# A change to a kernel

A Trainium2 kernel in raw Bass. Each change is traced through the code before it is run; then its result is given, and at the end why.

## The inputs

From the reference program:

~~~python
kernel_name = 'mk_decoder_postln_d2_seqx_r8_3a38f2'
~~~

The reference program's inputs, by name, type and shape:

~~~text
x: float32 [16, 64, 512]
ctx_4096: float32 [16, 64, 512]
mask_1x1xSxS2_ff0: float32 [1, 1, 64, 64]
L0_attn_wq: float32 [4096, 512]
L0_attn_wk: float32 [1024, 512]
L0_attn_wv: float32 [1024, 512]
L0_attn_wo: float32 [512, 4096]
L0_xattn_Wq: float32 [512, 64]
L0_xattn_Wkv: float32 [1024, 64]
L0_xattn_Wout: float32 [64, 512]
L0_xattn_b_out: float32 [64]
L0_xattn_g: float32 [1, 64, 1]
L0_ffn_gate_q: int32 [1792, 512]
L0_ffn_gate_s: float32 [1792, 4]
L0_ffn_up_q: int32 [1792, 512]
L0_ffn_up_s: float32 [1792, 4]
L0_ffn_down_q: int32 [512, 1792]
L0_ffn_down_s: float32 [512, 14]
L1_attn_w_qkv: float32 [512, 6144]
L1_attn_w_o: float32 [4096, 512]
L1_xattn_q_proj_w: float32 [4096, 512]
L1_xattn_k_proj_w: float32 [1024, 512]
L1_xattn_v_proj_w: float32 [1024, 512]
L1_xattn_o_proj_w: float32 [512, 4096]
L1_xattn_q_norm_w: float32 [128]
L1_xattn_k_norm_w: float32 [128]
L1_ffn_W_base: float32 [512, 512]
L1_ffn_b_base: float32 [512]
L1_ffn_W_gate: float32 [8, 512]
L1_ffn_W_thr: float32 [512]
L1_ffn_b_thr: float32 [1]
L1_ffn_A_w: float32 [8, 16, 512]
L1_ffn_B_w: float32 [8, 512, 16]
~~~

## The kernel

This version passes the check below. Parts that the changes do not touch are left out, as marked.

~~~python
from contextlib import ExitStack
import concourse.bass as bass
from concourse import mybir
F32 = mybir.dt.float32
F32R = mybir.dt.float32r
I32 = mybir.dt.int32
ALU = mybir.AluOpType
ACT = mybir.ActivationFunctionType
AX_X = mybir.AxisListType.X
P = 128
B, S, DM = 16, 64, 512
TOK = B * S
NT = TOK // P
KT = DM // P
NKV, G, HD = 8, 4, 128
HALF = TOK // 2
# ... lines 17 to 19 left out
FI = 1792
FSTEP = 256
NF = FI // FSTEP
E_, R_ = 8, 16
GC = E_ * R_ + E_ + 2
NEG = -1.0e30
def wait(eng, sem, n):
    if isinstance(n, int) and n <= 0:
        return
    eng.wait_ge(sem, n)
def carry_waits(eng, waits_passed):
    eng.sem_inc(waits_passed, 1)
def units(rms):
# ... lines 33 to 79 left out
def program(nc, a):
    with ExitStack() as ctx:
# ... lines 82 to 86 left out
        xTh = keep("xTh", [P, KT, TOK], F32R)
        xTl = keep("xTl", [P, KT, TOK], F32R)
        cTh = keep("cTh", [P, KT, TOK], F32R)
        cTl = keep("cTl", [P, KT, TOK], F32R)
        ident = keep("ident", [P, P])
# ... lines 92 to 98 left out
        pb = [banks[:, i * 512:(i + 1) * 512] for i in range(8)]
# ... lines 100 to 103 left out
            def sb(name, shape, dt=F32):
                return sa.enter_context(nc.sbuf_tensor(name, shape, dt))
# ... lines 106 to 143 left out
            def sb(name, shape, dt=F32):
                return sx.enter_context(nc.sbuf_tensor(name, shape, dt))
# ... lines 146 to 182 left out
        with ExitStack() as sf:
            def sb(name, shape, dt=F32):
                return sf.enter_context(nc.sbuf_tensor(name, shape, dt))
            f_q = sb("f_q", [P, 3, 1024], I32)
            f_s = sb("f_s", [P, 3, 1024])
            f_sg = sb("f_sg", [P, 2, HALF])
            f_w = sb("f_w", [P, 3, 1024])
            f_wh = sb("f_wh", [P, 3, 1024], F32R)
            f_wl = sb("f_wl", [P, 3, 1024], F32R)
            f_it = sb("f_it", [P, 2, HALF])
# ... lines 193 to 198 stand in the diff
            NGW = KT * DM + KT * GC + DM
            GW = (NGW + 127) // 128 * 128
            g_raw = sb("g_raw", [P, GW])
            g_h = sb("g_h", [P, GW], F32R)
            g_l = sb("g_l", [P, GW], F32R)
            g_bb = sb("g_bb", [P, DM])
            g_bt = sb("g_bt", [P, 1])
            g_hid = sb("g_hid", [P, NT, E_ * R_])
            g_lg = sb("g_lg", [P, NT, E_ + 2])
# ... lines 208 to 220 left out
        def f32(ap):
            return ap.bitcast(F32)
# ... lines 223 to 227 left out
        def xtile(t):
            return X[:, t * DM:(t + 1) * DM] if isinstance(t, int) else X[:, bass.ds(t * DM, DM)]
        const_in = sem("const_in")
        const_set = sem("const_set")
        pool_passed = sem("pool_passed")
# ... lines 233 to 261 left out
        ld_o = [sem(f"ld_o{c}") for c in range(4)]
        ld_b = sem("ld_b")
        pt_in = [sem(f"pt_in{n}") for n in range(2)]
        pq_out = sem("pq_out")
        turned = nc.dram_tensor("turned", (2, P, 512), F32, kind="Internal").ap()
        xs = {n: sem("x_" + n) for n in (
            "w0", "w1", "w2", "wneg", "wsp", "wos", "woc", "u", "u_out", "bm", "bc", "cin", "ctin0", "ctin1", "xhi", "xsp", "chi",
            "csp", "k", "kneg", "kexp", "kt", "ekt", "g", "gt", "m", "krz", "mr", "q", "qmax", "qsub", "qexp",
# ... lines 270 to 275 stand in the diff
        def stage_end(name):
            return {"attn0": (A["x_added"], 64), "xattn0": (xs["xcp"], 8), "ffn0": (fs["add"], NF * NT),
                    "attn1": (A["x_added"], 128), "xattn1": (A["x_added"], 192)}[name]
        def dve_norm_stats(dve, name, t, src):
            n = 8 * LN_NORMS[name]
            nc.vector.bn_stats(st6[:, t, :], src).then_inc(ln_bn, 1)
            dve.wait_ge(ln_bn, 2 * (n + t) + 1)
            nc.vector.bn_aggr(mv[:, t, :], st6[:, t, :]).then_inc(ln_bn, 1)
            dve.wait_ge(ln_bn, 2 * (n + t) + 2)
            nc.vector.tensor_scalar(var_eps[:, t:t + 1], mv[:, t, 1:2], EPS, None, ALU.add).then_inc(ln_stat, 1)
# ... lines 286 to 290 left out
        def dve_normalise(dve, name, t, src, dst):
            dve.wait_ge(ln_rstd, 8 * LN_NORMS[name] + t + 1)
            nc.vector.tensor_scalar(dst, src, mv[:, t, 0:1], rstd[:, t:t + 1],
                                    ALU.subtract, ALU.mult).then_inc(ln_done, 1)
        def pe_transpose_tile(pe, name, t, bank, free):
# ... lines 296 to 298 left out
            for k in range(KT):
                last = nc.tensor.transpose(bank[:, k * P:(k + 1) * P], X[:, t * DM + k * P:t * DM + (k + 1) * P],
                                           ident[:, :])
            last.then_inc(xt_done, 1)
        def act_transpose_tile(act, name, t, bank):
            n = 8 * XT_NORMS[name]
            act.wait_ge(xt_done, n + t + 1)
            nc.scalar.activation(xTh[:, :, t * P:(t + 1) * P], bank[:, :].rearrange("p (k n) -> p k n", k=KT),
                                 ACT.Copy).then_inc(xt_hi, 1)
        def dve_transpose_tile(dve, name, t, bank):
            n = 8 * XT_NORMS[name]
            dve.wait_ge(xt_hi, n + t + 1)
            nc.vector.tensor_tensor(xTl[:, :, t * P:(t + 1) * P], bank[:, :].rearrange("p (k n) -> p k n", k=KT),
                                    f32(xTh[:, :, t * P:(t + 1) * P]), ALU.subtract).then_inc(xt_ready, 1)
        class Stage:
            def __init__(self, name, index, rms, before, w_in, w_out, bias_in, per_head_bias, scale):
                self.name, self.index, self.rms, self.before = name, index, rms, before
                self.w_in, self.w_out, self.bias_in = w_in, w_out, bias_in
                self.per_head_bias, self.scale = per_head_bias, scale
                self.units = units(rms)
# ... lines 319 to 325 left out
            def chunk_of(self, u):
                kind, g, _ = self.units[u]
# ... lines 328 to 334 left out
            def need(self, eng, name, n):
                if isinstance(n, int) and n <= 0:
# ... lines 337 to 347 left out
        def pt_wait(eng, st, i, pair, more):
            wait(eng, pt_in[pair % 2], 16 * (16 * st.index + 2 * i + pair // 2 + more))
        def late_bank(st, t):
            return pb[2 * (t % 2) + 2] if st.name == "attn1" else pb[t % 2]
        def input_quarter(n):
            half, k = n // 2, 2 * (n % 2)
            cols = slice(half * HALF, (half + 1) * HALF)
# ... lines 355 to 360 left out
        def sp_attention(sp, st):
# ... lines 362 to 390 left out
            elif st.before:
                sp.wait_ge(*stage_end(st.before))
            if st.name == "attn0":
                load_w(0, 0, 0)
                for n in range(4):
                    dst, src = input_quarter(n)
                    sp.dma_start(dst, src).then_inc(xr_in[n], 16)
                    if n == 1:
                        load_w(0, 1, 1)
                sp.dma_start(ident[:, :], a["ident"]).then_inc(const_in, 16)
# ... lines 401 to 412 left out
            def step(i, before, more):
                first, second = (1, 2) if st.rms else (0, 1)
                for c in range(5):
                    if more:
                        if c < 4:
                            st.need(sp, "wo_ready", 4 * (i - 1) + c + 1)
                        else:
                            st.need(sp, "w_ready", 6 * i + 6)
                        load_w(i + 1, c, c)
                    if before and c in (1, 3) and not st.rms:
                        move_out(i - 1, 2 + c // 2)
                    if before and c in (2, 4) and not st.rms:
                        move_in(i - 1, 1 + c // 2)
                if before and st.rms:
                    for pair in (2, 3):
                        move_out(i - 1, pair)
                        move_in(i - 1, pair)
                for c in range(4):
                    if more:
                        st.need(sp, "w_ready", 6 * (i + 1) + c + 1)
                    else:
                        st.need(sp, "wo_ready", 4 * (i - 1) + c + 1)
                    load_o(i, c, c)
                    if c in (second, second + 1):
                        move_in(i, c - second)
                    if c in (first, second):
                        move_out(i, c - first)
                if more:
                    load_bias(i + 1)
                    st.need(sp, "w_ready", 6 * (i + 1) + 5)
                    load_w(i + 1, 5, 4)
# ... lines 444 to 452 left out
        def pe_unit(pe, st, i, u):
# ... lines 454 to 463 left out
            if kind != "kv":
                cols = slice(n * HALF, (n + 1) * HALF)
# ... lines 466 to 477 left out
        def pe_attention(pe, st):
            def scores(i, pair):
# ... lines 480 to 483 left out
                for c in range(2):
                    for m in range(4):
                        col = pair * 2 * P + m * S
# ... lines 487 to 515 left out
            def probs_v(i, pair):
# ... lines 517 to 520 left out
                for t in range(2):
                    cols = slice(t * G * S, (t + 1) * G * S)
# ... lines 523 to 592 left out
        def act_attention(act, st):
            def unit(i, u):
# ... lines 595 to 611 left out
                if kind == "q":
                    nc.scalar.activation(q_sb[:, :, g * S:(g + 1) * S], bank[:, :].rearrange("p (c s) -> p c s", c=8),
                                         ACT.Copy).then_inc(A["q_free" if st.rms else "proj_free"], 1)
                else:
                    dst = k_sb[:, n * HALF:(n + 1) * HALF] if kind == "k" else \
                        vst[:, 4 * n:4 * n + 4, :].rearrange("p t d -> p (t d)")
                    nc.scalar.activation(dst, bank[:, :], ACT.Copy).then_inc(A["proj_free"], 1)
            def k_scale(i, n):
                st.need(act, "kt_done", 2 * i + n + 1)
                st.need(act, "kf_ready", 1)
                nc.scalar.activation(k_sb[:, n * HALF:(n + 1) * HALF], pb[3][:, :], ACT.Copy,
                                     scale=kfac[:, 0:1]).then_inc(A["kt_ready"], 1)
# ... lines 624 to 690 left out
        def dve_attention(dve, st):
# ... lines 692 to 803 left out
            def order(group):
                if st.rms:
                    return group
                both = []
# ... lines 808 to 875 left out
        def pool_attention(pool, st):
# ... lines 877 to 897 left out
            def step(i, before, more):
                if st.rms:
                    if before:
                        q_root(i - 1, 3)
                    for n in range(3):
                        k_root(i, n)
                    if before:
                        normalise(i - 1, 2)
                    if more:
                        pool_split_chunk(pool, st, i + 1, 0)
                        pool_split_chunk(pool, st, i + 1, 1)
                    split_v(i, 0)
                    k_root(i, 3)
                    if before:
                        normalise(i - 1, 3)
                    q_root(i, 0)
                    q_root(i, 1)
                    split_v(i, 1)
                    normalise(i, 0)
                    if more:
                        pool_split_chunk(pool, st, i + 1, 2)
                    normalise(i, 1)
                    if more:
                        pool_split_chunk(pool, st, i + 1, 3)
                    q_root(i, 2)
                    if more:
                        pool_split_chunk(pool, st, i + 1, 4)
                        pool_split_chunk(pool, st, i + 1, 5)
                else:
                    if before:
                        normalise(i - 1, 2)
                        normalise(i - 1, 3)
                    if more:
                        pool_split_chunk(pool, st, i + 1, 0)
                    normalise(i, 0)
                    if more:
                        pool_split_chunk(pool, st, i + 1, 1)
                    normalise(i, 1)
                    if more:
                        for c in range(2, 6):
                            pool_split_chunk(pool, st, i + 1, c)
# ... lines 939 to 1010 left out
        def x_run(eng, order, event, after=None):
# ... lines 1012 to 1027 left out
        def pe_xattn_setup(pe):
# ... lines 1029 to 1036 left out
            pe.wait_ge(xs["w2"], 32)
            pe.wait_ge(A["s_out"], 32)
            nc.tensor.matmul(pb[2][:, 0:1], x_blk[:, :], x_bg[:, 0:1], start=True, stop=True).then_inc(xs["bm"], 1)
        def pe_xattn(pe):
            pe.wait_ge(xs["wsp"], 1)
            pe.wait_ge(xs["u_out"], 1)
            def key_rows(s, q):
# ... lines 1044 to 1046 left out
                cols = slice(s * P, (s + 1) * P)
# ... lines 1048 to 1054 left out
            def query_rows(s, q):
# ... lines 1056 to 1061 left out
                cols = slice(s * P, (s + 1) * P)
# ... lines 1063 to 1069 left out
            def event(kind, u, q):
# ... lines 1071 to 1117 left out
                elif kind == "VAR":
                    wait(pe, xs["osq"], q + 1)
# ... lines 1120 to 1146 left out
        def act_xattn_setup(act, part):
            if part == 0:
                act.wait_ge(xs["w0"], 16)
                nc.scalar.activation(x_wraw[:, 1, :], x_wraw[:, 1, :], ACT.Copy, scale=-1.0).then_inc(xs["wneg"], 1)
                act.wait_ge(xs["wneg"], 1)
                nc.scalar.activation(x_wh[:, :, :], x_wraw[:, :, :], ACT.Copy).then_inc(xs["chi"], 1)
# ... lines 1153 to 1159 left out
            act.wait_ge(xs["cin"], 16)
            nc.scalar.activation(x_ch[:, :], x_craw[:, :], ACT.Copy).then_inc(xs["chi"], 1)
            act.wait_ge(ln_done, 1)
            nc.scalar.activation(x_xh[:, :], xtile(0), ACT.Copy).then_inc(xs["xhi"], 1)
        def act_xattn(act):
            act.wait_ge(xs["bc"], 1)
            def event(kind, u, q):
                b, s = u % 2, u // 2
                if kind == "xhi" and not (isinstance(q, int) and q == 0):
                    wait(act, xs["q"], 8 * q)
                    nc.scalar.activation(x_xh[:, :], xtile(q), ACT.Copy).then_inc(xs["xhi"], 1)
# ... lines 1171 to 1180 left out
                elif kind == "kc":
                    wait(act, xs["kt"], 8 * q + u + 1)
                    wait(act, xs["g"], q)
                    nc.scalar.activation(x_ekT[:, b, :, s * P:(s + 1) * P],
                                         XB["kt"][:, :].rearrange("p (n d) -> p n d", n=4), ACT.Copy).then_inc(xs["ekt"], 1)
                elif kind == "qc":
                    wait(act, xs["qt"], 8 * q + u + 1)
                    wait(act, xs["out"], q)
                    nc.scalar.activation(x_q[:, b, :, s * P:(s + 1) * P],
                                         XB["qt"][:, :].rearrange("p (h n) -> p h n", h=4), ACT.Copy).then_inc(xs["qcp"], 1)
                elif kind == "gt":
                    wait(act, xs["g"], q + 1)
                    wait(act, xs["m"], 2 * q)
                    nc.scalar.activation(x_gt[:, :], XB["gm"][:, :], ACT.Copy).then_inc(xs["gt"], 1)
# ... lines 1195 to 1198 left out
                elif kind == "sq":
                    wait(act, xs["out"], q + 1)
                    wait(act, xs["var"], q)
                    nc.scalar.activation(x_sq[:, :], XB["out"][:, :], ACT.Square, bias=x_bc[:, 0:1]).then_inc(xs["osq"], 1)
                elif kind == "xh":
                    wait(act, xt_done, q + 1)
                    cols = slice(q * P, q * P + P) if isinstance(q, int) else bass.ds(q * P, P)
                    nc.scalar.activation(xTh[:, :, cols], XB["gm"][:, :].rearrange("p (k n) -> p k n", k=KT),
                                         ACT.Copy).then_inc(xt_hi, 1)
# ... lines 1208 to 1214 left out
        def dve_xattn_setup(dve, part):
            if part == 0:
                dve.wait_ge(xs["w1"], 32)
                nc.vector.tensor_reduce(x_wos[:, :], x_wo[:, :, :], AX_X, ALU.add).then_inc(xs["wos"], 1)
                dve.wait_ge(xs["wos"], 1)
                nc.vector.scalar_tensor_tensor(
                    x_woc[:, :, :], x_wos[:, :].rearrange("p (k o) -> p k o", o=1).to_broadcast([P, 4, S]), -1.0 / S,
                    x_wo[:, :, :], ALU.mult, ALU.add).then_inc(xs["woc"], 1)
                return
            dve.wait_ge(xs["bm"], 1)
            nc.vector.tensor_tensor(x_bc[:, :], x_bg[:, 0:1], pb[2][:, 0:1], ALU.subtract).then_inc(xs["bc"], 1)
        def dve_xattn(dve):
            def event(kind, u, q):
# ... lines 1228 to 1236 left out
                elif kind == "qs":
                    wait(dve, xs["qmax"], 4 * q + u + 1)
                    wait(dve, xs["qn"], 8 * q + 2 * u - 2)
                    nc.vector.tensor_tensor(
                        heads, x_q2, x_qmx[:, u % 2, :].rearrange("p (h o) -> p h o", o=1).to_broadcast([P, 2 * XH, XD]),
                        ALU.subtract).then_inc(xs["qsub"], 1)
                elif kind == "sm":
                    wait(dve, xs["qexp"], 4 * q + u + 1)
                    nc.vector.tensor_reduce(x_qs[:, u % 2, :], heads, AX_X, ALU.add).then_inc(xs["qsum"], 1)
# ... lines 1246 to 1263 left out
                elif kind == "ve":
                    wait(dve, xs["var"], q + 1)
                    wait(dve, xs["pw"], q)
                    nc.vector.tensor_scalar(x_ve[:, :], XB["out"][:, 0:8], EPS, None, ALU.add).then_inc(xs["ve"], 1)
                elif kind == "y":
                    wait(dve, xs["br"], q + 1)
                    wait(dve, xs["r"], q)
                    nc.vector.scalar_tensor_tensor(x_y[:, :], x_oc[:, :], x_bg[:, 1:2], XB["out"][:, :], ALU.mult,
                                                   ALU.mult).then_inc(xs["y"], 1)
                elif kind == "bn":
# ... lines 1274 to 1276 left out
                    carry_waits(dve, dve_passed)
                    nc.vector.bn_aggr(mv[:, 0, :], st6[:, 0, :]).then_inc(ln_bn, 1)
                    dve.wait_ge(ln_bn, 2 * q + 18)
                    nc.vector.tensor_scalar(var_eps[:, 0:1], mv[:, 0, 1:2], EPS, None, ALU.add).then_inc(ln_stat, 1)
                elif kind == "xn":
# ... lines 1282 to 1284 left out
                    nc.vector.tensor_scalar(x_xn[:, :], x_r[:, :], mv[:, 0, 0:1], rstd[:, 0:1],
                                            ALU.subtract, ALU.mult).then_inc(ln_done, 1)
                elif kind == "xl":
                    dve.wait_ge(xt_hi, q + 1)
                    cols = slice(q * P, q * P + P) if isinstance(q, int) else bass.ds(q * P, P)
                    nc.vector.tensor_tensor(xTl[:, :, cols], XB["gm"][:, :].rearrange("p (k n) -> p k n", k=KT),
                                            f32(xTh[:, :, cols]), ALU.subtract).then_inc(xt_ready, 1)
            def after(kind, u, q):
                if kind == "m" and u == 1 and q == NT - 1:
                    dve.wait_ge(xs["kt"], 8 * NT)
                    dve.wait_ge(xs["qt"], 8 * NT)
                    for c in range(3):
                        dequantise(dve, 0, c)
            x_run(dve, X_DVE, event, after)
        def pool_xattn_setup(pool):
            pool.wait_ge(xs["chi"], 1)
            nc.gpsimd.tensor_tensor(x_wl[:, :, :], x_wraw[:, :, :], f32(x_wh[:, :, :]),
                                    ALU.subtract).then_inc(xs["wsp"], 1)
        def context_low(pool, q):
            wait(pool, xs["chi"], q + 2)
            nc.gpsimd.tensor_tensor(x_cl[:, :], x_craw[:, :], f32(x_ch[:, :]), ALU.subtract).then_inc(xs["csp"], 1)
        def input_low(pool, q):
            wait(pool, xs["xhi"], q + 1)
            nc.gpsimd.tensor_tensor(x_xl[:, :], xtile(q), f32(x_xh[:, :]), ALU.subtract).then_inc(xs["xsp"], 1)
        def pool_xattn(pool):
            pool.wait_ge(*stage_end("attn0"))
            def event(kind, u, q):
                b, s = u % 2, u // 2
                if kind == "chi" and not (isinstance(q, int) and q == 0):
                    wait(pool, xs["cin"], 16 * (q + 1))
                    wait(pool, xs["k"], 8 * q)
                    carry_waits(pool, pool_passed)
                    nc.gpsimd.tensor_scalar(x_ch[:, :], x_craw[:, :], 1.0, 0.0, ALU.mult, ALU.add).then_inc(xs["chi"], 1)
# ... lines 1318 to 1321 left out
                elif kind == "cl" and not (isinstance(q, int) and q == 0):
                    context_low(pool, q)
                elif kind == "xl" and not (isinstance(q, int) and q == 0):
                    input_low(pool, q)
                elif kind == "en":
                    wait(pool, xs["qrec"], 4 * q + s + 1)
                    wait(pool, xs["qt"], 8 * q + u - 3)
                    nc.gpsimd.tensor_tensor(
                        x_en[:, u % 4, :].rearrange("p (h d) -> p h d", h=XH),
                        x_e[:, u % 4, :].rearrange("p (h d) -> p h d", h=XH),
                        x_qr[:, s % 2, XH * b:XH * b + XH].rearrange("p (h o) -> p h o", o=1).to_broadcast([P, XH, XD]),
                        ALU.mult).then_inc(xs["qn"], 1)
                elif kind == "r":
                    wait(pool, xs["y"], q + 1)
                    wait(pool, ln_done, 8 + q)
                    nc.gpsimd.tensor_tensor(x_r[:, :], x_y[:, :], xtile(q), ALU.add).then_inc(xs["r"], 1)
# ... lines 1338 to 1340 left out
                elif kind == "cp":
                    wait(pool, ln_done, 8 + q + 1)
                    carry_waits(pool, pool_passed)
                    nc.gpsimd.tensor_copy(xtile(q), x_xn[:, :]).then_inc(xs["xcp"], 1)
            def after(kind, u, q):
                if kind == "cp" and q == NT - 2:
                    low_weight(pool, 0, 0)
                    low_weight(pool, 0, 1)
            x_run(pool, X_POOL, event, after)
# ... lines 1350 to 1382 stand in the diff
                            w = f_gate(m, which, k)
# ... lines 1384 to 1491 stand in the diff
                dve_norm_stats(dve, "ffn0", t, xtile(t))
                if t >= 1:
                    dve_normalise(dve, "ffn0", t - 1, xtile(t - 1), xtile(t - 1))
                if t >= 5:
                    dve_transpose_tile(dve, "ffn0", t - 5, pb[(t - 5) % 2])
            dve_normalise(dve, "ffn0", NT - 1, xtile(NT - 1), xtile(NT - 1))
# ... lines 1498 to 1506 stand in the diff
                cols = slice(n * HALF, (n + 1) * HALF)
                wait(pool, fs["ihi"], 4 * i + u + 1)
                nc.gpsimd.tensor_tensor(f_il[:, m, cols], f_it[:, u % 2, :], f32(f_ih[:, m, cols]),
                                        ALU.subtract).then_inc(fs["i"], 1)
            def split_context(h):
                pool.wait_ge(fs["cin"], 16 * (h + 1))
                for m in range(2):
                    k = 2 * h + m
                    carry_waits(pool, pool_passed)
                    nc.gpsimd.tensor_scalar(cTh[:, k, :], f_c[:, m, :], 1.0, 0.0, ALU.mult,
                                            ALU.add).then_inc(fs["chi"], 1)
# ... lines 1518 to 1542 stand in the diff
            [slice(k * DM, (k + 1) * DM) for k in range(KT)]
        def g_part(tile, k, what):
            if what == "base":
                return tile[:, k * DM:(k + 1) * DM]
            if what == "gate":
                return tile[:, KT * DM + k * GC:KT * DM + k * GC + 2 * P]
            return tile[:, KT * DM + KT * GC:NGW]
        def sp_ffn1(sp):
            sp.wait_ge(A["wo_ready"], 96)
            sp.dma_start(g_bb[:, :], a["g_bbase"].to_broadcast([P, DM])).then_inc(gs["in3"], 16)
            sp.dma_start(g_bt[:, :], a["g_bthr"].to_broadcast([P, 1])).then_inc(gs["in3"], 16)
# ... lines 1554 to 1563 left out
        def pool_split_ffn1(pool, n):
            cols = G_PARTS[n]
            pool.wait_ge(gs["in0"] if n == 0 else gs["in1"] if n == 1 else gs["in2"], 16)
            nc.gpsimd.tensor_scalar(g_h[:, cols], g_raw[:, cols], 1.0, 0.0, ALU.mult, ALU.add).then_inc(gs["hi"], 1)
            pool.wait_ge(gs["hi"], n + 1)
            nc.gpsimd.tensor_tensor(g_l[:, cols], g_raw[:, cols], f32(g_h[:, cols]),
                                    ALU.subtract).then_inc(gs["w"], 1)
        def pool_ffn1(pool):
            pool.wait_ge(gs["in3"], 32)
            for t in range(NT):
                pool.wait_ge(xt_done, 24 + t + 1)
                nc.gpsimd.tensor_tensor(xtile(t), xtile(t), g_bb[:, :], ALU.add).then_inc(gs["xb"], 1)
            for t in range(NT):
                pool_norm_root(pool, "ffn1", t)
        def dve_ffn1(dve):
# ... lines 1579 to 1583 left out
            def spread(per_tile, n):
                return per_tile.rearrange("p (t o) -> p t o", o=1).to_broadcast([P, NT, n])
            def route():
                link(nc.vector.tensor_reduce(g_mx[:, :], g_lg[:, :, 0:E_], AX_X, ALU.max))
                dve.wait_ge(gs["in3"], 32)
                nc.vector.tensor_scalar(g_e[:, :, E_:E_ + 2], g_lg[:, :, E_:E_ + 2], g_bt[:, 0:1], -1.0,
                                        ALU.add, ALU.mult)
                nc.vector.tensor_tensor(g_e[:, :, 0:E_], g_lg[:, :, 0:E_], spread(g_mx[:, :], E_),
                                        ALU.subtract).then_inc(gs["res"], 1)
                dve.wait_ge(gs["exp"], 1)
                nc.vector.tensor_scalar(g_sum[:, 1, :], g_e[:, :, E_], 1.0, None, ALU.add)
                link(nc.vector.tensor_reduce(g_sum[:, 0, :], g_e[:, :, 0:E_], AX_X, ALU.add))
                link(nc.vector.reciprocal(g_rec[:, :, :], g_sum[:, :, :]))
                link(nc.vector.tensor_tensor(g_ad[:, :, :], g_e[:, :, 0:E_], spread(g_rec[:, 0, :], E_), ALU.mult))
                link(nc.vector.scalar_tensor_tensor(g_w[:, :, :], spread(g_rec[:, 1, :], E_), -0.125,
                                                    g_ad[:, :, :], ALU.mult, ALU.add))
                link(nc.vector.tensor_scalar(g_w[:, :, :], g_w[:, :, :], 0.0, None, ALU.max))
                link(nc.vector.tensor_reduce(g_ws[:, 0, :], g_w[:, :, :], AX_X, ALU.add))
                link(nc.vector.tensor_scalar(g_ws[:, 1, :], g_ws[:, 0, :], 0.0, None, ALU.is_equal))
                link(nc.vector.tensor_tensor(g_ws[:, 0, :], g_ws[:, 0, :], g_ws[:, 1, :], ALU.add))
                link(nc.vector.reciprocal(g_wr[:, :], g_ws[:, 0, :]))
                link(nc.vector.tensor_tensor(g_wn[:, :, :], g_w[:, :, :], spread(g_wr[:, :], E_), ALU.mult))
            def weigh(n):
                rows = slice(4 * n, 4 * n + 4)
                dve.wait_ge(gs["hd"], 4 * n + 4)
                nc.vector.scalar_tensor_tensor(
# ... lines 1610 to 1612 left out
                    ALU.mult, ALU.mult).then_inc(gs["z"], 1)
            def low_z(n):
                dve.wait_ge(gs["zhi"], n + 1)
                nc.vector.tensor_tensor(g_zl[:, 4 * n:4 * n + 4, :], pb[6 + n][:, :].rearrange("p (t n) -> p t n", t=4),
                                        f32(g_zh[:, 4 * n:4 * n + 4, :]), ALU.subtract).then_inc(gs["zr"], 1)
# ... lines 1618 to 1642 left out
        def act_hidden(act, t):
            act.wait_ge(gs["ev"], t + 1)
            nc.scalar.activation(g_hid[:, t, :], GATE[t % 2][:, 0:E_ * R_], ACT.Copy).then_inc(gs["hd"], 1)
# ... lines 1646 to 1654 left out
        def pe_ffn1(pe):
# ... lines 1656 to 1666 left out
            def transpose(n):
                pe.wait_ge(gs["z"], n + 1)
                for m in range(4):
                    last = nc.tensor.transpose(pb[6 + n][:, m * P:(m + 1) * P], g_z[:, 4 * n + m, :], ident[:, :])
                last.then_inc(gs["zt"], 1)
            def experts(t):
                pe.wait_ge(gs["zr"], t // 4 + 1)
                mm3(pb[t][:, :], (g_zh[:, t, :], g_zl[:, t, :]),
                    (g_part(g_h, 0, "up"), g_part(g_l, 0, "up")), False, True).then_inc(gs["p2"], 1)
# ... lines 1676 to 1692 left out
        def act_ffn1(act):
# ... lines 1694 to 1697 left out
            for n in range(2):
                act.wait_ge(gs["zt"], n + 1)
                nc.scalar.activation(g_zh[:, 4 * n:4 * n + 4, :], pb[6 + n][:, :].rearrange("p (t n) -> p t n", t=4),
                                     ACT.Copy).then_inc(gs["zhi"], 1)
# ... lines 1702 to 1719 left out
        def _(act):
            for n in range(4):
                act.wait_ge(xr_in[n], 16)
                nc.scalar.activation(input_split(xTh, n), input_quarter(n)[0], ACT.Copy).then_inc(x0_hi, 1)
# ... lines 1724 to 1730 left out
        def _(dve):
            for n in range(4):
                dve.wait_ge(x0_hi, n + 1)
                nc.vector.tensor_tensor(input_split(xTl, n), input_quarter(n)[0], f32(input_split(xTh, n)),
                                        ALU.subtract).then_inc(x0_ready, 1)
# ... lines 1736 to 1752 left out
def kernel(**inputs):
# ... lines 1754 to 1757 left out
    def col(w):
        return w.T.reshape(-1, P, w.shape[0]).transpose(1, 0, 2)
    def chunks(wq, wk, wv, order):
# ... lines 1761 to 1763 left out
        parts = {"q": q, "k": k, "v": w}
# ... lines 1765 to 1777 left out
    gu = np.stack([gq, uq]).transpose(3, 4, 2, 0, 1, 5).reshape(NF, 2, P, 1024)
    dq = v["L0_ffn_down_q"].T.reshape(NF, 1, 2, P, DM).transpose(0, 1, 3, 2, 4).reshape(NF, 1, P, 1024)
    f_q = np.concatenate([gu, dq], axis=1)
    sc = lambda s: s.T.reshape(KT, NF, 2, P)
    gus = np.stack([sc(v["L0_ffn_gate_s"]), sc(v["L0_ffn_up_s"])]).transpose(2, 3, 0, 1, 4).reshape(NF, 2, 1024)
    ds = v["L0_ffn_down_s"].T.reshape(NF, 1, 1024)
    f_s = np.concatenate([gus, ds], axis=1)
# ... lines 1785 to 1792 left out
    gate = np.concatenate([v["L1_ffn_A_w"].reshape(E_ * R_, DM), v["L1_ffn_W_gate"], v["L1_ffn_W_thr"][None],
                           np.zeros((1, DM), np.float32)], axis=0)
    up = v["L1_ffn_B_w"].transpose(0, 2, 1).reshape(E_ * R_, DM)
# ... lines 1796 to 1834 left out
~~~

## The check

Each version is built for the chip and then run in the instruction-level simulator with its race detector on. The run must end, and the outputs must be finite and agree with the reference within bounds. A version can fail by a data race, a semaphore race, a deadlock, NaN or inf, wrong values, a read of memory that it has not written, or a refusal by the build. The simulator fills memory that was never written with NaN and refuses most reads of bytes that still belong to an earlier tile.

## Change 1, to the kernel above

~~~diff
--- before.py
+++ after.py
@@ -193,6 +193,9 @@
             f_ih = sb("f_ih", [P, 2, TOK], F32R)
             f_il = sb("f_il", [P, 2, TOK], F32R)
             f_c = sb("f_c", [P, 2, TOK])
+            f_t = sb("f_t", [P, 2, 4, HALF])
+            f_sr = sb("f_sr", [P, P])
+            f_sc = sb("f_sc", [P, NF * 16])
         with ExitStack() as sg:
             def sb(name, shape, dt=F32):
                 return sg.enter_context(nc.sbuf_tensor(name, shape, dt))
@@ -270,6 +273,8 @@
             "qsum", "qrec", "qn", "qt", "qcp", "out", "oc", "osq", "var", "ve", "pw", "br", "y", "r", "xcp")}
         fs = {n: sem("f_" + n) for n in (
             "in0", "in1", "in2", "dq", "whi", "w", "gu", "sg", "it", "ihi", "i", "dn", "add", "cin", "chi", "c")}
+        for n, earlier in (("part", "osq"), ("both", "y"), ("all", "r")):
+            fs[n] = xs[earlier]
         gs = {n: sem("g_" + n) for n in (
             "in0", "in1", "in2", "in3", "hi", "w", "p1", "ev", "hd", "ch", "exp", "z", "zt", "zhi", "zr", "p2", "res", "xb",
             "out")}
@@ -1350,33 +1355,47 @@
         def sp_ffn0(sp):
             def load(i):
                 for c in range(3):
-                    wait(sp, fs["dq"], 3 * (i - 1) + c + 1)
-                    q, s = a["f_q"], a["f_s"]
-                    if isinstance(i, int):
-                        q, s = q[i, c], s[i:i + 1, c].to_broadcast([P, 1024])
+                    if c == 2 or i < 2:
+                        wait(sp, fs["dq"], 3 * i + c - 2 if i < 2 else 4 + i - 1)
                     else:
-                        q = q[bass.ds(i, 1), c].rearrange("o p n -> p (o n)")
-                        s = s[bass.ds(i, 1), c].to_broadcast([P, 1024])
-                    sp.dma_start(f_q[:, c, :], q).then_inc(fs[f"in{c}"], 16)
-                    sp.dma_start(f_s[:, c, :], s).then_inc(fs[f"in{c}"], 16)
+                        wait(sp, fs["whi"], 3 * (i - 1) + c + 1)
+                    sp.dma_start(f_q[:, c, :], a["f_q"][i, c]).then_inc(fs[f"in{c}"], 16)
+                    if c == 2 or i == 0:
+                        sp.dma_start(f_s[:, c, :], a["f_s"][i:i + 1, c].to_broadcast([P, 1024])).then_inc(fs[f"in{c}"], 16)
             sp.wait_ge(xs["k"], 64)
             sp.wait_ge(xs["q"], 64)
             load(0)
             load(1)
             sp.wait_ge(*stage_end("xattn0"))
+            for i in range(NF):
+                sp.dma_start(f_sr[16 * i:16 * i + 16, :], a["f_s"][i, 0:2].rearrange("m (r o) -> (m r) o", r=8)
+                             ).then_inc(xs["w2"], 16)
             sp.dma_start(f_c[:, :, :], a["ctxT"][:, 0:2, :]).then_inc(fs["cin"], 16)
             sp.wait_ge(fs["c"], 2)
             sp.dma_start(f_c[:, :, :], a["ctxT"][:, 2:4, :]).then_inc(fs["cin"], 16)
-            with sp.Fori(2, NF) as i:
+            for i in range(2, NF):
                 load(i)
         def f_gate(m, which, k):
             return slice((which * KT + k) * P, (which * KT + k + 1) * P)
+        F_BANKS = (0, 1, 2, 3, 6, 7)
+        F_DOWN = ((f_wh[:, 2], f_wl[:, 2]), (f_wl[:, 0], f_wl[:, 1]))
+        def f_nth(i, u):
+            return 4 * (i - 1) + u
+        def f_bank(i, u, p):
+            return pb[F_BANKS[(8 * f_nth(i, u) + p) % 6]]
+        def f_product(i, u, p):
+            return 6 + 8 * f_nth(i, u) + p
+        def f_scale(i, u, which, k):
+            col = 16 * i + 8 * (u % 2) + 4 * which + k
+            return f_sc[:, col:col + 1]
+        def f_part(u, j):
+            return f_t[:, u % 2, j, :]
         def pe_ffn0(pe, first_half):
-            def step(i, units):
+            def first_step(units):
                 for u in units:
                     n, m = u // 2, u % 2
-                    wait(pe, fs["w"], 3 * i + m + 1)
-                    wait(pe, fs["it"], 4 * i + u - 1)
+                    wait(pe, fs["w"], m + 1)
+                    wait(pe, fs["it"], u - 1)
                     cols = slice(n * HALF, (n + 1) * HALF)
                     for which in range(2):
                         for k in range(KT):
@@ -1384,108 +1403,163 @@
                             last = mm3(pb[2 * which + u % 2][:, :], (f_wh[:, m, w], f_wl[:, m, w]),
                                        (xTh[:, k, cols], xTl[:, k, cols]), k == 0, k == KT - 1)
                     last.then_inc(fs["gu"], 1)
+            def groups(i, u):
+                n, m = u // 2, u % 2
+                cols = slice(n * HALF, (n + 1) * HALF)
+                pe.wait_ge(fs["whi"], 3 * i + m + 1)
+                for p in range(8):
+                    before = 8 * f_nth(i, u) + p - 6
+                    if before >= 0:
+                        pe.wait_ge(*((fs["both"], NT + before // 2 + 1) if p % 2 else (fs["part"], NT + before // 2 + 1)))
+                    elif p == 0:
+                        pe.wait_ge(fs["it"], 4)
+                        pe.wait_ge(fs["dq"], 4)
+                    w = f_gate(m, p // 4, p % 4)
+                    nc.tensor.matmul(f_bank(i, u, p)[:, :], f_wh[:, m, w], xTh[:, p % 4, cols], start=True, stop=False)
+                    nc.tensor.matmul(f_bank(i, u, p)[:, :], f_wh[:, m, w], xTl[:, p % 4, cols], start=False,
+                                     stop=True).then_inc(fs["gu"], 1)
             def down(i, tiles):
+                d_h, d_l = F_DOWN[i % 2]
                 for t in tiles:
-                    wait(pe, fs["w"], 3 * i + 3)
+                    wait(pe, fs["w"], 3 + i)
                     wait(pe, fs["i"], 4 * i + (2 if t < 4 else 4))
                     wait(pe, fs["add"], 8 * i + t - 1)
                     for m in range(2):
                         h = slice(t * P, (t + 1) * P)
                         w = slice(m * DM, (m + 1) * DM)
                         last = mm3(pb[4 + t % 2][:, :], (f_ih[:, m, h], f_il[:, m, h]),
-                                   (f_wh[:, 2, w], f_wl[:, 2, w]), m == 0, m == 1)
+                                   (d_h[:, w], d_l[:, w]), m == 0, m == 1)
                     last.then_inc(fs["dn"], 1)
             if first_half:
-                step(0, [0, 1])
+                first_step([0, 1])
                 return
             pe.wait_ge(xt_ready, 8)
-            step(0, [2, 3])
-            down(0, range(4))
-            with pe.Fori(1, NF) as i:
-                step(i, [0, 1])
-                down(i - 1, range(4, NT))
-                step(i, [2, 3])
-                down(i, range(4))
+            first_step([2, 3])
+            pe.wait_ge(xs["w2"], 32 + 16 * NF)
+            nc.tensor.transpose(pb[7][:, 0:NF * 16], f_sr[0:NF * 16, :], ident[0:NF * 16, 0:NF * 16]).then_inc(fs["gu"], 1)
+            down(0, (0, 1))
+            for i in range(1, NF):
+                groups(i, 0)
+                down(i - 1, (2, 3))
+                groups(i, 1)
+                down(i - 1, (4, 5))
+                groups(i, 2)
+                down(i - 1, (6, 7))
+                groups(i, 3)
+                down(i, (0, 1))
+            down(NF - 1, (2, 3))
             for t in range(4, NT):
                 down(NF - 1, [t])
                 pe_transpose_tile(pe, "ffn0", t - 4, pb[t % 2], (fs["it"], 4 * NF))
             for t in range(4, NT):
                 pe_transpose_tile(pe, "ffn0", t, pb[t % 2], (fs["it"], 4 * NF))
         def high_weight(act, i, c):
-            wait(act, fs["dq"], 3 * i + c + 1)
-            if c < 2:
-                wait(act, fs["gu"], 4 * (i - 1) + 3 + c)
-            else:
-                wait(act, fs["dn"], 8 * i)
-            nc.scalar.activation(f_wh[:, c, :], f_w[:, c, :], ACT.Copy).then_inc(fs["whi"], 1)
+            wait(act, fs["dq"], c + 1 if i == 0 else 4 + i)
+            if c == 2:
+                wait(act, fs["dn"], 8 * (i - 1))
+            dst = F_DOWN[i % 2][0] if c == 2 else f_wh[:, c, :]
+            nc.scalar.activation(dst, f_w[:, c, :], ACT.Copy).then_inc(fs["whi"], 1)
         def act_ffn0(act):
             def silu(i, u):
-                wait(act, fs["gu"], 4 * i + u + 1)
+                if i == 0:
+                    act.wait_ge(fs["gu"], u + 1)
+                    gate = pb[u % 2][:, :]
+                else:
+                    act.wait_ge(fs["all"], NT + 2 * f_nth(i, u) + 1)
+                    gate = f_part(u, 0)
                 wait(act, fs["it"], 4 * i + u - 1)
-                nc.scalar.activation(f_sg[:, u % 2, :], pb[u % 2][:, :], ACT.Silu).then_inc(fs["sg"], 1)
+                nc.scalar.activation(f_sg[:, u % 2, :], gate, ACT.Silu).then_inc(fs["sg"], 1)
             def high_hidden(i, u):
                 n, m = u // 2, u % 2
                 wait(act, fs["it"], 4 * i + u + 1)
                 wait(act, fs["dn"], 8 * (i - 1) + 4 * n + 4)
                 nc.scalar.activation(f_ih[:, m, n * HALF:(n + 1) * HALF], f_it[:, u % 2, :],
                                      ACT.Copy).then_inc(fs["ihi"], 1)
-            def step(i, before, more):
-                silu(i, 0)
-                silu(i, 1)
-                high_hidden(i, 0)
-                if before:
-                    high_weight(act, i, 2)
-                silu(i, 2)
-                high_hidden(i, 1)
-                if more:
-                    high_weight(act, i + 1, 0)
-                silu(i, 3)
-                high_hidden(i, 2)
-                high_hidden(i, 3)
-                if more:
-                    high_weight(act, i + 1, 1)
-            step(0, False, True)
-            with act.Fori(1, NF - 1) as i:
-                step(i, True, True)
-            step(NF - 1, True, False)
+            def integers(i, m):
+                act.wait_ge(fs[f"in{m}"], 32 + 16 * i)
+                act.wait_ge(fs["gu"], 3 + m if i == 1 else f_product(i - 1, 2 + m, 7))
+                nc.scalar.activation(f_wh[:, m, :], f_q[:, m, :], ACT.Copy).then_inc(fs["whi"], 1)
+            def parts(i, u, js):
+                for j in js:
+                    act.wait_ge(fs["gu"], f_product(i, u, 2 * j))
+                    if j == 0:
+                        act.wait_ge(fs["dq"], 4)
+                        act.wait_ge(fs["it"], 4 * i + u - 1)
+                    nc.scalar.activation(f_part(u, j), f_bank(i, u, 2 * j)[:, :], ACT.Copy,
+                                         scale=f_scale(i, u, j // 2, 2 * (j % 2))).then_inc(fs["part"], 1)
+            silu(0, 0)
+            silu(0, 1)
+            high_hidden(0, 0)
+            silu(0, 2)
+            high_hidden(0, 1)
+            integers(1, 0)
+            silu(0, 3)
+            high_hidden(0, 2)
+            high_hidden(0, 3)
+            integers(1, 1)
+            for i in range(1, NF):
+                for u in range(4):
+                    parts(i, u, (0, 1))
+                    if (i, u) != (1, 0):
+                        high_hidden(i - (u == 0), (u - 1) % 4)
+                    parts(i, u, (2, 3))
+                    silu(i, u)
+                    if u == 0 and i > 1:
+                        integers(i, 1)
+                    if u == 1:
+                        high_weight(act, i, 2)
+                    if u == 3 and i < NF - 1:
+                        integers(i + 1, 0)
+            high_hidden(NF - 1, 3)
             for t in range(NT):
                 act_transpose_tile(act, "ffn0", t, pb[t % 2])
         def dequantise(dve, i, c):
-            wait(dve, fs[f"in{c}"], 32 * (i + 1))
-            wait(dve, fs["w"], 3 * (i - 1) + c + 1)
+            dve.wait_ge(fs[f"in{c}"], 32 * (i + 1))
+            if i > 0:
+                dve.wait_ge(fs["w"], 2 + i)
             nc.vector.tensor_tensor(f_w[:, c, :], f_q[:, c, :], f_s[:, c, :], ALU.mult).then_inc(fs["dq"], 1)
         def dve_ffn0(dve):
             def hidden(i, u):
                 wait(dve, fs["sg"], 4 * i + u + 1)
                 wait(dve, fs["i"], 4 * i + u - 1)
-                nc.vector.tensor_tensor(f_it[:, u % 2, :], pb[2 + u % 2][:, :], f_sg[:, u % 2, :],
-                                        ALU.mult).then_inc(fs["it"], 1)
+                up = pb[2 + u % 2][:, :]
+                if i > 0:
+                    dve.wait_ge(fs["all"], NT + 2 * f_nth(i, u) + 2)
+                    up = f_part(u, 2)
+                nc.vector.tensor_tensor(f_it[:, u % 2, :], up, f_sg[:, u % 2, :], ALU.mult).then_inc(fs["it"], 1)
             def add(i, t):
                 wait(dve, fs["dn"], 8 * i + t + 1)
                 wait(dve, fs["add"], 8 * (i - 1) + t + 1 if t < 4 else 8 * i + 4)
                 nc.vector.tensor_tensor(xtile(t), pb[4 + t % 2][:, :], xtile(t), ALU.add).then_inc(fs["add"], 1)
-            def step(i, before, more):
-                hidden(i, 0)
-                hidden(i, 1)
-                if before:
-                    for t in range(4, NT):
-                        add(i - 1, t)
-                hidden(i, 2)
-                if more:
-                    dequantise(dve, i + 1, 0)
-                hidden(i, 3)
-                if not more:
-                    return
-                for t in range(4):
-                    add(i, t)
-                    if t == 1:
-                        dequantise(dve, i + 1, 1)
-                dequantise(dve, i + 1, 2)
+            def parts(i, u):
+                for j in range(4):
+                    dve.wait_ge(fs["gu"], f_product(i, u, 2 * j + 1))
+                    dve.wait_ge(fs["part"], NT + 4 * f_nth(i, u) + j + 1)
+                    nc.vector.scalar_tensor_tensor(f_part(u, j), f_bank(i, u, 2 * j + 1)[:, :],
+                                                   f_scale(i, u, j // 2, 2 * (j % 2) + 1), f_part(u, j), ALU.mult,
+                                                   ALU.add).then_inc(fs["both"], 1)
             dve.wait_ge(xs["xcp"], 8)
-            step(0, False, True)
-            with dve.Fori(1, NF - 1) as i:
-                step(i, True, True)
-            step(NF - 1, True, False)
+            for u in range(4):
+                hidden(0, u)
+            dve.wait_ge(fs["gu"], 5)
+            nc.vector.tensor_copy(f_sc[:, :], pb[7][:, 0:NF * 16]).then_inc(fs["dq"], 1)
+            dve.wait_ge(fs["dq"], 4)
+            add(0, 0)
+            add(0, 1)
+            for i in range(1, NF):
+                for u in range(4):
+                    parts(i, u)
+                    if u == 0:
+                        dequantise(dve, i, 2)
+                    if u < 3:
+                        add(i - 1, 2 * u + 2)
+                    elif i < NF - 1:
+                        add(i, 0)
+                    hidden(i, u)
+                    if u < 3:
+                        add(i - 1, 2 * u + 3)
+                    elif i < NF - 1:
+                        add(i, 1)
             for t in range(NT):
                 add(NF - 1, t)
                 wait(dve, fs["add"], 8 * (NF - 1) + t + 1)
@@ -1498,9 +1572,9 @@
             for t in range(3, NT):
                 dve_transpose_tile(dve, "ffn0", t, pb[t % 2])
         def low_weight(pool, i, c):
-            wait(pool, fs["whi"], 3 * i + c + 1)
-            nc.gpsimd.tensor_tensor(f_wl[:, c, :], f_w[:, c, :], f32(f_wh[:, c, :]),
-                                    ALU.subtract).then_inc(fs["w"], 1)
+            pool.wait_ge(fs["whi"], c + 1 if i == 0 else 3 * i + 3)
+            w_h, w_l = F_DOWN[i % 2] if c == 2 else (f_wh[:, c, :], f_wl[:, c, :])
+            nc.gpsimd.tensor_tensor(w_l, f_w[:, c, :], f32(w_h), ALU.subtract).then_inc(fs["w"], 1)
         def pool_ffn0(pool):
             def low_hidden(i, u):
                 n, m = u // 2, u % 2
@@ -1518,25 +1592,23 @@
                     pool.wait_ge(fs["chi"], k + 1)
                     nc.gpsimd.tensor_tensor(cTl[:, k, :], f_c[:, m, :], f32(cTh[:, k, :]),
                                             ALU.subtract).then_inc(fs["c"], 1)
-            def step(i, before, more):
-                low_hidden(i, 0)
-                low_hidden(i, 1)
-                if before:
-                    low_weight(pool, i, 2)
-                low_hidden(i, 2)
-                if more:
-                    low_weight(pool, i + 1, 0)
-                low_hidden(i, 3)
-                if more:
-                    low_weight(pool, i + 1, 1)
+            def total(i, u, which):
+                pool.wait_ge(fs["both"], NT + 4 * f_nth(i, u) + 2 * which + 2)
+                nc.gpsimd.tensor_tensor(f_part(u, 2 * which), f_part(u, 2 * which), f_part(u, 2 * which + 1),
+                                        ALU.add).then_inc(fs["all"], 1)
             pool.wait_ge(xs["out"], NT)
             low_weight(pool, 0, 2)
-            step(0, False, True)
-            split_context(0)
-            split_context(1)
-            with pool.Fori(1, NF - 1) as i:
-                step(i, True, True)
-            step(NF - 1, True, False)
+            for u in range(4):
+                low_hidden(0, u)
+            for i in range(1, NF):
+                for u in range(4):
+                    total(i, u, 0)
+                    total(i, u, 1)
+                    low_hidden(i, u)
+                    if u == 1:
+                        low_weight(pool, i, 2)
+                    if i == 3 and u in (1, 3):
+                        split_context(u // 2)
             for t in range(NT):
                 pool_norm_root(pool, "ffn0", t)
         G_PARTS = [slice(KT * DM, KT * DM + KT * GC), slice(KT * DM + KT * GC, NGW)] + \
~~~

### Trace

1. Inventory, in diff order.
- Buffers: adds `f_t` (16384 B per partition), `f_sr` (512 B) and `f_sc` (448 B).
- Semaphores: `fs["part"]`, `fs["both"]`, `fs["all"]` alias `xs["osq"]`, `xs["y"]`, `xs["r"]`.
- `sp_ffn0`: new waits, no scale loads for c<2 after i=0, seven `f_sr` loads on `xs["w2"]`, and a Python loop in place of `Fori`.
- PE: `first_step`, `groups` over banks 0, 1, 2, 3, 6, 7, a scale transpose into `pb[7]`, and `down` alternating between two weight pairs.
- ACT: `integers`, `parts`, a new step order.
- DVE: `parts`, the `f_sc` copy on `dq`, a new order.
- Pool: `total`, `low_weight` for c=2 only, and `split_context` moved inside the loop.

2. Aliased semaphores. Could an old wait be met by a new increment? `osq` is raised by ACT in "sq", `y` by DVE, `r` by Pool, once per q, so each ends xattn0 at 8. The new increments come from those same three engines, and the new waits all start at `NT + 1`. `xs["w2"]` stands at 32 after setup; seven loads of 16 give 144, and PE waits for `32 + 16 * NF` = 144, the full sum. That closes it.

3. Scale layout. `a["f_s"][i, 0:2]` viewed as `(m r) o` with r=8 fills 16 rows of 128 per i, so 112 rows. The transpose gives `pb[7][:, 0:112]`, and column `16*i + 8*m + 4*which + k` matches the (which, k) order of `f_gate`. The operands are SBUF fp32 into PSUM, and DVE copies them to SBUF, which is a legal path.

4. `gu` counts. `first_step` gives 4 and the transpose gives 5, so the first product arrives at 6 = `f_product(1,0,0)`. For i=1, `integers` waits for 3 or 4, the last i=0 readers of `f_wh[:, 0]` and `f_wh[:, 1]`. For i=2, m=0 it waits for `f_product(1,2,7)` = 6+16+7 = 29, the last m=0 reader. The counts agree.

5. Bank reuse. Product n uses slot n%6 and waits on product n-6. For (1,0), p=6: before=0, so `part` ≥ 9, the first ACT read. For p=7: before=1, so `both` ≥ 9, the first DVE read. For (6,3), p=7: n=191, before=185, so `both` ≥ 8+93, which is product 185's reader. At the first products, `it` ≥ 4 frees banks 0 to 3 and `dq` ≥ 4 frees bank 7. No PSUM conflict appears here.

6. Down weights. For i=1 `high_weight` writes `f_wl[:, 0]`. Could PE still read it from step 0? ACT has already passed `gu` ≥ 4 in `integers(1, 1)`. For i=2 it writes `f_wh[:, 2]` after `dn` ≥ 8, when `down(0)` is complete. `w` reaches 3+i and `dequantise(i, 2)` waits for 2+i, so `f_w[:, 2]` is free.

7. `f_t` slots. `parts(i, u)` with j=0 waits for `it` ≥ 4i+u-1, the hidden product of u-2. At (1,2) that is 5, which is hidden(1,0), the last reader of slot 0. `total` reads j=1 and j=3 before `all`, and hidden waits on `all`. Sound.

8. Loads into `f_q`. `load(1)` waits for `dq` ≥ 1, 2, 3. `load(2)` waits for `whi` ≥ 4 and 5, then `dq` ≥ 5. `whi` is 3 after the `high_weight` calls of i=0, then `integers(1,0)` makes 4, `integers(1,1)` 5 and `high_weight(1,2)` 6. `in0` is 32 after `load(0)`, 48 after `load(1)` and 64 after `load(2)`; `integers(2,0)` asks for `32 + 16 * 2` = 64. The thresholds match, but does SP reach `load(2)`?

9. SP's program order is: `load(0)`, `load(1)`, `stage_end("xattn0")`, the `f_sr` loads, the first `f_c` load, `sp.wait_ge(fs["c"], 2)`, the second `f_c` load, and only then `for i in range(2, NF): load(i)`. In the printed code `fs["c"]` is raised only in `split_context`, once per m, so the value 2 needs `split_context(0)` to finish.

10. When does Pool run it? The removed lines called `split_context(0)` and `split_context(1)` after step 0, before the loop. The new line is `if i == 3 and u in (1, 3): split_context(u // 2)`. So h=0 runs at i=3, u=1, after `total(3, 0, 0)` through `low_hidden(3, 1)`.

11. Can Pool get there without `load(2)`? At i=2, `total(2, 0, 0)` waits for `both` ≥ 8 + 4*4 + 2 = 26. DVE raises that in `parts(2, 0)`, which waits for `gu` ≥ `f_product(2, 0, 1)` = 6+32+1 = 39. PE's `groups(2, 0)` waits for `whi` ≥ 7, which comes from `integers(2, 0)`. ACT there waits for `in0` ≥ 64, and the value is 48 until `load(2)` issues.

12. The cycle: SP stands at `c` ≥ 2 ahead of `load(2)`; Pool needs `both` ≥ 26 before it can raise `c`; DVE needs PE; PE needs ACT's `whi` ≥ 7; ACT needs SP's `load(2)`. Could another queue issue the load, or another `load` come earlier? `load` is local to `sp_ffn0`, and only `load(0)` and `load(1)` precede the wait. Nothing breaks the cycle.

13. Does anything stop the run before that? Walking i=1: `add(0,2)` needs `dn` 3, which PE gives after `groups(1,0)`; `high_hidden(1,2)` needs `dn` 8, given after `groups(1,2)`; `down(1,(0,1))` needs `w` 4, `i` 6 and `add` 7 and 8, all supplied in u=1 and u=2. Step i=1 runs through, and ACT stops at the end of its u=3.

14. Remaining places. `f_sr` loads follow `xcp` ≥ 8, `f_sc` is copied before `dq` ≥ 4, and `parts` waits on that. The final transposes into `pb[0]` and `pb[1]` wait for `it` ≥ 28, after all part reads. The left-out allocations prevent an exact space total, but the printed ones do not exceed the partition.

15. Weighing. The counts, banks and slots in steps 2 to 8 close. The cycle in step 12 holds on every schedule, because each link is a semaphore wait in one engine's program order. The forecast is a deadlock at the end of FFN step i=1, with SP waiting on `fs["c"]` and ACT on `fs["in0"]`.

Verdict before the run: it deadlocks (chance of passing: 2 in 100).

### Result

The version deadlocked.

~~~text
DeadlockException: Deadlock detected!
simulate(): machine quiescent with 17 timeline(s) still parked — deadlock:
  core 0 I-10173: parked on SemWait { wait: SyncWait { sync_type: semaphore, id: 221, ant_name: Some("f_in0"), wait_mode: sem_ge_imm, wait_value: Some(64), wait_reg: None }, receive_overhead_ns: 4 }
  core 0 I-12757: parked on SemWait { wait: SyncWait { sync_type: semaphore, id: 227, ant_name: Some("f_gu"), wait_mode: sem_ge_imm, wait_value: Some(39), wait_reg: None }, receive_overhead_ns: 11 }
  core 0 I-15608: parked on SemWait { wait: SyncWait { sync_type: semaphore, id: 230, ant_name: Some("f_ihi"), wait_mode: sem_ge_imm, wait_value: Some(8), wait_reg: None }, receive_overhead_ns: 35 }
[cut]
~~~

## Trying a fix

Step 12 found it, on steps 9 to 11: `f_in0` at 64 is ACT in `integers(2, 0)`, `f_gu` at 39 is DVE in `parts(2, 0)`. `f_ihi` at 8 fits Pool's `low_hidden(1, 3)`, one stop before step 11's `total`. The printed message is cut before SP's line.

~~~diff
--- before.py
+++ after.py
@@ -1372,8 +1372,9 @@
                              ).then_inc(xs["w2"], 16)
             sp.dma_start(f_c[:, :, :], a["ctxT"][:, 0:2, :]).then_inc(fs["cin"], 16)
-            sp.wait_ge(fs["c"], 2)
-            sp.dma_start(f_c[:, :, :], a["ctxT"][:, 2:4, :]).then_inc(fs["cin"], 16)
             for i in range(2, NF):
                 load(i)
+                if i == 4:
+                    sp.wait_ge(fs["c"], 2)
+                    sp.dma_start(f_c[:, :, :], a["ctxT"][:, 2:4, :]).then_inc(fs["cin"], 16)
         def f_gate(m, which, k):
             return slice((which * KT + k) * P, (which * KT + k + 1) * P)
~~~

`load(4)` needs `whi` 10 and 11 and `dq` 7, all raised by the end of u=0 of i=3. Pool then raises `c` to 2 at u=1, SP issues the second `f_c` load, and `split_context(1)` gets `cin` 32 at u=3. `load(5)` needs `whi` 13, which comes only later. The buffer is still reused after `c` 2, and no count or space changes. The remaining risk is a fault in steps i=2 to 6, which never ran to the end. Chance of passing: 87 in 100.

The patched version passed the check.

The pass confirms that `c` reaches 2 once SP has issued `load(2)` to `load(4)` before waiting; the patched version was not run on a chip. It is a cure. Nothing of the change is given up: Pool's first split already follows `whi` 11 and `dq` 7, and `whi` 13 for `load(5)` already follows that split. Placing the wait directly after `load(3)` would also break the cycle.

## Why change 1 failed

The deciding rule comes from the code: a wait in an engine's program order holds back every later instruction of that engine, so SP's wait on `fs["c"]` may stand only where the raiser needs nothing that SP issues after it.

Before the change the SP wait stood in the same place, but Pool ran both splits straight after its step 0, which needs no `load(2)`.

The Trainium skill's page on debugging hangs names an unsatisfiable set of semaphore waits as a cause, so a chip would hang too (not run).

The trace in hindsight. The forecast of a deadlock was right, and steps 9 to 12 decided it. One step is false. Step 13 says "Step i=1 runs through"; Pool does not finish it, because ACT's `high_hidden(1, 3)` comes at i = 2, u = 0, behind `integers(2, 0)`. The `both` ≥ 26 link of step 11 is a true need (8 + 16 + 2) but is not where Pool stops. SP's own wait on `fs["c"]` is not among the printed lines; the pass of the patched version, which moves only that wait and the load behind it, bears that link out. That pass also shows no checker fault in banks or slots on these inputs.

To carry over. When a producer's work is moved later inside a loop, find every wait on its semaphore and check whether the producer, at its new position, needs something, directly or through other engines, that the waiting engine issues only after that wait.
